# Two pre-norm graph layers: attention-propagated convolution, then score-weighted values

A Trainium2 kernel in Tile, and a series of changes to it. Each change is traced through the code, then its result is given.

The kernel handles 128 graphs in 64 pairs, with the 128 nodes on partitions and all five engines fed by one unrolled Python loop. `strassen0` and `strassen1` do the feature matmuls of the two layers as seven block products each in `ps_m` banks, while VectorE combines the partial results. Between those products the loop issues the next pair's attention weights, its transposes and an earlier pair's softmax through `steps` and `end`. Columns of per-node scores are spread along the free dimension by `spread_pair`, either with PE transposes or with a 32×32 VectorE transpose and a DRAM round trip. Semaphores and slots come from the tile framework: a tile takes a slot of its tag at its first write, after every reader of the slot's earlier tile.

## The reference

~~~python
import numpy as np
import jax
import jax.numpy as jnp
def _softmax(x, axis=-1):
    return jax.nn.softmax(x, axis=axis)
def _gelu(x):
    return jax.nn.gelu(x, approximate=True)
def _silu(x):
    return jax.nn.silu(x)
def _sigmoid(x):
    return jax.nn.sigmoid(x)
def _layernorm(x, axis=-1, eps=1e-5):
    m = jnp.mean(x, axis=axis, keepdims=True)
    v = jnp.var(x, axis=axis, keepdims=True)
    return (x - m) / jnp.sqrt(v + eps)
def _scatter_add(tgt, idx, src, axis=0):
    return tgt.at[idx].add(src)
def _segment_sum(src, seg, n):
    return jax.ops.segment_sum(src, seg, n)
kernel_name = 'mk_adj_preln_d2_adj_512_a450c2'
def setup_inputs(seed: int = 0):
    np.random.seed(seed)
    _w = jnp.asarray
    def _rec_inputs():
        import jax
        import jax.numpy as jnp
        _gk = jax.random.key(seed)
        x = -0.0002928 + 1 * jax.random.normal(jax.random.fold_in(_gk, 1), (128, 128, 512), jnp.float32)
        _a = jax.random.bernoulli(jax.random.fold_in(_gk, 2), 0.03125, (128, 128, 128))
        _a = jnp.logical_or(_a, jnp.swapaxes(_a, -1, -2))
        _a = jnp.logical_or(_a, jnp.eye(128, dtype=bool))
        _af = _a.astype(jnp.float32)
        _af = _af * jax.random.uniform(jax.random.fold_in(_gk, 3), (128, 128, 128), jnp.float32, 0.05, 1)
        adj = _af
        _nm = jnp.ones((128, 128), dtype=bool)
        nodemask = jnp.where(_nm, 1.0, 0.0).astype(jnp.float32)
        return x, adj, nodemask
    x, adj, nodemask = _rec_inputs()
    def _L0_gnn_setup():
        import jax, jax.numpy as jnp
        import numpy as np
        B, N, DIN, DOUT, K = (4, 2048, 512, 512, 3)
        key = jax.random.key(seed)
        ks = jax.random.split(key, 8)
        X = jax.random.normal(ks[0], (B, N, DIN), dtype=jnp.float32)
        A = jax.random.uniform(ks[1], (B, N, N), dtype=jnp.float32)
        Wv = jax.random.normal(ks[2], (DIN, DOUT), dtype=jnp.float32) * 0.02
        bv = jax.random.normal(ks[3], (DOUT,), dtype=jnp.float32) * 0.02
        aw = jax.random.normal(ks[4], (2 * DOUT, 1), dtype=jnp.float32) * 0.05
        ab = jax.random.normal(ks[5], (1,), dtype=jnp.float32) * 0.05
        Wk = jax.random.normal(ks[6], (K, DIN, DOUT), dtype=jnp.float32) * 0.02
        bk = jax.random.normal(ks[7], (K, DOUT), dtype=jnp.float32) * 0.02
        return {'X': X, 'A': A, 'Wv': Wv, 'bv': bv, 'aw': aw, 'ab': ab, 'Wk': Wk, 'bk': bk}
    _L0_gnn_all = _L0_gnn_setup()
    _L0_gnn_in = {k: v for k, v in _L0_gnn_all.items() if k in ('Wv', 'bv', 'aw', 'ab', 'Wk', 'bk', )}
    del _L0_gnn_all
    def _L1_gnn_setup():
        import jax, jax.numpy as jnp
        import numpy as np
        B, N, IN_DIM, ATT_DIM = (2, 8192, 512, 512)
        key = jax.random.key(seed)
        k1, k2, k3, k4 = jax.random.split(key, 4)
        X = jax.random.normal(k1, (B, N, IN_DIM), dtype=jnp.float32)
        adj = jax.random.uniform(k2, (B, N, N), dtype=jnp.float32)
        mask = jnp.ones((B, N), dtype=jnp.float32)
        Wqk = jax.random.normal(k3, (IN_DIM, 2 * ATT_DIM), dtype=jnp.float32) / np.sqrt(IN_DIM)
        Wv = jax.random.normal(k4, (IN_DIM, IN_DIM), dtype=jnp.float32) / np.sqrt(IN_DIM)
        return {'X': X, 'adj': adj, 'mask': mask, 'Wqk': Wqk, 'Wv': Wv}
    _L1_gnn_all = _L1_gnn_setup()
    _L1_gnn_in = {k: v for k, v in _L1_gnn_all.items() if k in ('Wqk', 'Wv', )}
    del _L1_gnn_all
    return {
        "x": x,
        "adj": adj,
        "nodemask": nodemask,
        "L0_gnn_Wv": _L0_gnn_in["Wv"],
        "L0_gnn_bv": _L0_gnn_in["bv"],
        "L0_gnn_aw": _L0_gnn_in["aw"],
        "L0_gnn_ab": _L0_gnn_in["ab"],
        "L0_gnn_Wk": _L0_gnn_in["Wk"],
        "L0_gnn_bk": _L0_gnn_in["bk"],
        "L1_gnn_Wqk": _L1_gnn_in["Wqk"],
        "L1_gnn_Wv": _L1_gnn_in["Wv"],
    }
def reference(x, adj, nodemask, L0_gnn_Wv, L0_gnn_bv, L0_gnn_aw, L0_gnn_ab, L0_gnn_Wk, L0_gnn_bk, L1_gnn_Wqk, L1_gnn_Wv):
    import jax
    import jax.numpy as jnp
    def _L0_gnn_ref(X, A, Wv, bv, aw, ab, Wk, bk):
        import jax, jax.numpy as jnp
        import numpy as np
        B, N, DIN, DOUT, K = (4, 2048, 512, 512, 3)
        d = Wv.shape[1]
        Xw = X @ Wv + bv
        sj = Xw @ aw[:d, 0]
        si = Xw @ aw[d:, 0]
        e = jax.nn.leaky_relu(sj[:, None, :] + si[:, :, None] + ab[0], negative_slope=0.2)
        alpha_matrix = A * jnp.exp(e)
        transition = alpha_matrix / (jnp.sum(alpha_matrix, axis=-1, keepdims=True) + 1e-12)
        H = jnp.zeros(X.shape[:-1] + (d,), dtype=X.dtype)
        Xk = X
        for k in range(Wk.shape[0]):
            H = H + Xk @ Wk[k] + bk[k]
            Xk = jnp.einsum('bij,bjd->bid', transition, Xk)
        return jax.nn.relu(H)
    def _L1_gnn_ref(X, adj, mask, Wqk, Wv):
        import jax, jax.numpy as jnp
        import numpy as np
        B, N, IN_DIM, ATT_DIM = (2, 8192, 512, 512)
        qk = X @ Wqk
        q, k = jnp.split(qk, 2, axis=-1)
        v = X @ Wv
        att_dim = q.shape[-1]
        inv_scale = 1.0 / jnp.sqrt(jnp.float32(att_dim))
        k_m = k * mask[:, :, None]
        agg = jnp.einsum('bij,bjd->bid', adj, k_m)
        w = inv_scale * mask * jnp.einsum('bid,bid->bi', q, agg)
        L = jax.nn.softmax(w, axis=1)[:, :, None] * v
        return L
    h = jnp.maximum(_layernorm(x, axis=-1), 0.0)
    x = x + _L0_gnn_ref(h, adj, L0_gnn_Wv, L0_gnn_bv, L0_gnn_aw, L0_gnn_ab, L0_gnn_Wk, L0_gnn_bk)
    h = jnp.maximum(_layernorm(x, axis=-1), 0.0)
    x = x + _L1_gnn_ref(h, adj, nodemask, L1_gnn_Wqk, L1_gnn_Wv)
    return x
~~~

## The kernel

This version passes the check below.

~~~python
from contextlib import ExitStack
import concourse.bass as bass
import concourse.tile as tile
from concourse import mybir
from concourse.masks import make_identity
from concourse._compat import with_exitstack
FP = mybir.dt.float32
AF = mybir.ActivationFunctionType
OP = mybir.AluOpType
AX = mybir.AxisListType
@with_exitstack
def kernel_body(
    ctx: ExitStack,
    tc: tile.TileContext,
    x: bass.AP,
    adj: bass.AP,
    nodemask: bass.AP,
    wv0: bass.AP,
    bv0: bass.AP,
    aw: bass.AP,
    ab: bass.AP,
    wk: bass.AP,
    bk: bass.AP,
    wqk: bass.AP,
    wv1: bass.AP,
    out: bass.AP,
):
    nc = tc.nc
    B, N, D = x.shape
    K = wk.shape[0]
    P = 128
    DC = D // P
    HC = DC // 2
    HD = D // 2
    G = 2
    S32 = 32
    Q = P // S32
    NP = B // G
    EPS = 1e-5
    assert N == P and B <= P and B % G == 0 and D == 4 * P and K == 3
    const = ctx.enter_context(tc.tile_pool(name="const", bufs=1))
    loads = ctx.enter_context(tc.tile_pool(name="loads", bufs=3))
    front = ctx.enter_context(tc.tile_pool(name="front", bufs=2))
    small = ctx.enter_context(tc.tile_pool(name="small", bufs=3))
    ps_m = ctx.enter_context(tc.tile_pool(name="ps_m", bufs=4, space=bass.MemoryType.PSUM))
    ps_t = ctx.enter_context(tc.tile_pool(name="ps_t", bufs=4, space=bass.MemoryType.PSUM))
    dram = ctx.enter_context(tc.tile_pool(name="dram", bufs=3, space=bass.MemoryType.DRAM))
    setup_ctx = ExitStack()
    setup = setup_ctx.enter_context(tc.tile_pool(name="setup", bufs=1))
    late = {}
    def bcast(ap, offset, n):
        return bass.AP(tensor=ap.tensor, offset=ap.offset + offset, ap=[[0, P], [1, n]])
    xg, ag, agb = {}, {}, {}
    def load(p):
        s = slice(p * G, (p + 1) * G)
        xg[p] = loads.tile([P, G, D], FP, name="xg")
        nc.sync.dma_start(xg[p], x[s].rearrange("b n d -> n b d"))
        ag[p] = loads.tile([P, G, N], FP, name="ag")
        nc.sync.dma_start(ag[p], adj[s].rearrange("b n m -> n b m"))
        agb[p] = loads.tile([P, G, Q, S32], FP, name="agb", bufs=2)
        v = adj[s].rearrange("g (q b) (c i) -> c b (g q) i", b=S32, i=S32)
        for c in range(Q):
            nc.gpsimd.dma_start(agb[p][c * S32:(c + 1) * S32].rearrange("p g q i -> p (g q) i"), v[c])
    nc.scalar.preload_act_table_set("natural_log_exp_and_others")
    load(0)
    e01 = setup.tile([P, HC, 2, HD], FP, name="e01")
    nm = setup.tile([B, N], FP, name="nm")
    ab_bc = setup.tile([P, 1], FP, name="ab_bc")
    wpool = setup_ctx.enter_context(tc.tile_pool(name="wpool", bufs=2))
    uctx = ExitStack()
    upool = uctx.enter_context(tc.tile_pool(name="upool", bufs=2))
    aw_bc = upool.tile([P, 2, D], FP, name="aw_bc", bufs=1)
    nc.sync.dma_start(aw_bc.rearrange("p a d -> p (a d)"), bcast(aw, 0, 2 * D))
    bv_bc = upool.tile([P, D], FP, name="bv_bc", bufs=1)
    ident = const.tile([P, P], FP, name="ident")
    make_identity(nc, ident)
    eps = const.tile([P, 1], FP, name="eps")
    nc.vector.memset(eps, EPS)
    def spread(dst, col):
        nc.tensor.transpose(dst, col.to_broadcast([P, P]), ident)
    def wqk_chunk(a, o):
        w = wpool.tile([P, DC, P], FP, name=f"w{a}")
        at = a * D + o * P
        nc.scalar.dma_start(w, wqk[:, at:at + P].rearrange("(c p) o -> p c o", p=P))
        return w
    wchunks = {o: [wqk_chunk(a, o) for a in range(2)] for o in range(2)}
    u_bc = const.tile([P, 2, D], FP, name="u_bc")
    ucol = small.tile([P, 2, DC], FP, name="ucol", bufs=1)
    ccol = small.tile([P, 2], FP, name="ccol", bufs=1)
    cz = const.tile([P, 1], FP, name="cz")
    maskT = const.tile([P, B], FP, name="maskT")
    wscale = const.tile([P, B], FP, name="wscale")
    def attention_weights():
        for c in range(DC):
            w = upool.tile([P, D], FP, name="wv0_sb")
            nc.sync.dma_start(w, wv0[c * P:(c + 1) * P])
            for a in range(2):
                junk = front.tile([P, D], FP, name="junk", bufs=1)
                nc.vector.scalar_tensor_tensor(junk, w, 1.0, aw_bc[:, a, :], op0=OP.mult,
                                               op1=OP.mult, accum_out=ucol[:, a, c:c + 1])
        nc.sync.dma_start(bv_bc, bcast(bv0, 0, D))
        nc.sync.dma_start(ab_bc, bcast(ab, 0, 1))
        nc.sync.dma_start(nm, nodemask)
        for a in range(2):
            pu = ps_t.tile([P, DC, P], FP, name="pt")
            for c in range(DC):
                spread(pu[:, c, :], ucol[:, a, c:c + 1])
            nc.scalar.copy(u_bc[:, a, :], pu.rearrange("p c i -> p (c i)"))
        for a in range(2):
            junk = front.tile([P, D], FP, name="junk", bufs=1)
            nc.vector.scalar_tensor_tensor(junk, bv_bc, 1.0, aw_bc[:, a, :],
                                           op0=OP.mult, op1=OP.mult, accum_out=ccol[:, a:a + 1])
        nc.vector.tensor_scalar(cz, ccol[:, 0:1], ccol[:, 1:2], ab_bc, op0=OP.add, op1=OP.add)
        pm = ps_t.tile([P, DC, P], FP, name="pt")
        nc.tensor.transpose(pm[:, 0, :B], nm, ident[:B, :B])
        nc.scalar.copy(maskT, pm[:, 0, :B])
        nc.scalar.activation(wscale, maskT, AF.Copy, scale=float(D) ** -0.5)
    def rows(dst, w, kh):
        for c in range(DC):
            at = c * P + kh * HC * S32
            nc.sync.dma_start(dst[c * S32:(c + 1) * S32],
                              w[at:at + HC * S32].rearrange("(f a) o -> a f o", a=S32))
    def block0(pool, name, kh, nh):
        t = pool.tile([P, K, HC, HD], FP, name=name)
        rows(t[:, 0], wk[0, :, nh * HD:(nh + 1) * HD], kh)
        for k in range(1, K):
            src = wk[k, kh * HD:(kh + 1) * HD, nh * HD:(nh + 1) * HD]
            nc.sync.dma_start(t[:, k], src.rearrange("(c p) o -> p c o", p=P))
        return t
    def combine(b11, b12, b21, b22, name, shape):
        t = [const.tile([P] + shape, FP, name=f"{name}{i}") for i in range(1, 5)]
        nc.vector.tensor_sub(t[0], b12, b11)
        nc.vector.tensor_sub(t[1], b22, t[0])
        nc.vector.tensor_sub(t[2], b22, b12)
        nc.vector.tensor_sub(t[3], b21, t[1])
        return dict(zip((5, 6, 7, 4, 1, 2, 3), t + [b11, b21, b22]))
    bsum = const.tile([P, D], FP, name="bsum")
    blocks0, right0 = {}, {}
    def stacked_weights():
        blocks0["b11"] = block0(const, "b11", 0, 0)
        blocks0["b12"] = block0(bpool, "b12", 0, 1)
        blocks0["b22"] = block0(const, "b22", 1, 1)
        blocks0["b21"] = block0(const, "b21", 1, 0)
        nc.sync.dma_start(bsum, bcast(bk, 0, D))
        for k in range(1, K):
            t = bpool.tile([P, D], FP, name="bk_bc")
            nc.sync.dma_start(t, bcast(bk, k * D, D))
            nc.vector.tensor_add(bsum, bsum, t)
    e = {(kh, nh): e01 if (kh, nh) == (0, 1) else
         const.tile([P, HC, 2, HD], FP, name=f"e{kh}{nh}") for kh in range(2) for nh in range(2)}
    right1 = {}
    def score_matrix():
        pm = [ps_m.tile([P, D], FP, name="pm") for _ in range(DC)]
        for o in range(DC):
            ws = wchunks.pop(o)
            wt = []
            for a in range(2):
                p = ps_t.tile([P, DC, P], FP, name="pt")
                for c in range(DC):
                    nc.tensor.transpose(p[:, c, :], ws[a][:, c, :], ident)
                t = wpool.tile([P, D], FP, name=f"wt{a}")
                if a:
                    nc.scalar.copy(t, p.rearrange("p c i -> p (c i)"))
                else:
                    nc.scalar.copy(t.rearrange("p (f c a) -> p f c a", f=Q, c=DC),
                                   p.rearrange("p c (f a) -> p f c a", f=Q))
                wt.append(t)
            if o + 2 < DC:
                wchunks[o + 2] = [wqk_chunk(a, o + 2) for a in range(2)]
            for c in range(DC):
                nc.tensor.matmul(pm[c], wt[0][:, c * P:(c + 1) * P], wt[1],
                                 start=(o == 0), stop=(o == DC - 1))
        for c in range(DC):
            for nh in range(2):
                nc.scalar.copy(e[c // HC, nh][:, c % HC, 0, :], pm[c][:, nh * HD:(nh + 1) * HD])
    def norm_relu(src, name, pool):
        mv = small.tile([P, G, 2], FP, name="mv")
        for j in range(G):
            st = small.tile([P, 6], FP, name="st")
            nc.vector.bn_stats(st, src[:, j, :])
            nc.vector.bn_aggr(mv[:, j, :], st)
        mean, var = mv[:, :, 0], mv[:, :, 1]
        r = small.tile([P, 6, G], FP, name="r")
        nc.scalar.activation(r[:, 0], var, AF.Ln, bias=eps)
        nc.scalar.activation(r[:, 1], r[:, 0], AF.Exp, scale=-0.5)
        nc.vector.tensor_mul(r[:, 2], r[:, 1], r[:, 1])
        nc.vector.scalar_tensor_tensor(r[:, 3], var, EPS, r[:, 2], op0=OP.add, op1=OP.mult)
        nc.vector.tensor_scalar(r[:, 4], r[:, 3], -0.5, 1.5, op0=OP.mult, op1=OP.add)
        rs = small.tile([P, 2, G], FP, name="rs")
        nc.vector.tensor_mul(rs[:, 0], r[:, 1], r[:, 4])
        nc.vector.scalar_tensor_tensor(rs[:, 1], mean, -1.0, rs[:, 0], op0=OP.mult, op1=OP.mult)
        h = pool.tile([P, G, D], FP, name=name)
        for j in range(G):
            nc.scalar.activation(h[:, j, :], src[:, j, :], AF.Relu,
                                 bias=rs[:, 1, j:j + 1], scale=rs[:, 0, j:j + 1])
        return h
    cols = [const.tile([P, S32], FP, name=f"col{i}") for i in range(6)]
    for t in cols:
        nc.gpsimd.memset(t, 0.0)
    H, HV, S, PZ, X, SX, AT, T, TT, X1, H2, X2, SX2 = ({} for _ in range(13))
    def norm0(p):
        if p + 1 < NP and p + 1 not in xg:
            load(p + 1)
        h = H[p] = norm_relu(xg[p], "h", front)
        HV[p] = by_blocks(h)
    def score_sums(p):
        h = H[p]
        s = S[p] = cols[p % 3]
        for j in range(G):
            for a in range(2):
                junk = front.tile([P, D], FP, name="junk", bufs=1)
                nc.vector.scalar_tensor_tensor(junk, h[:, j, :], 1.0, u_bc[:, a, :], op0=OP.mult,
                                               op1=OP.mult, accum_out=s[:, a * G + j:a * G + j + 1])
        PZ[p] = spread_pair(s, "pz", p > 0)
    def by_blocks(h):
        hd = dram.tile([G, P, D], FP, name="hd")
        nc.sync.dma_start(hd.rearrange("g n d -> n g d"), h)
        hv = front.tile([P, G, Q, P], FP, name="hv")
        v = hd.rearrange("g (q b) (c i) -> c b (g q) i", b=S32, i=P)
        for c in range(DC):
            nc.sync.dma_start(hv[c * S32:(c + 1) * S32].rearrange("p g q i -> p (g q) i"), v[c])
        return hv
    def transposed(hv, dst):
        for j in range(G):
            nc.vector.transpose(dst[:, j].rearrange("p f (n b) -> p f n b", n=Q),
                                hv[:, j].rearrange("p n (f a) -> p f n a", f=Q))
    def spread_pair(col, name, by_dma):
        if by_dma:
            t = small.tile([P, S32], FP, name=f"{name}t", bufs=1)
            nc.vector.transpose(t, col)
            d = dram.tile([G, Q, S32], FP, name=f"{name}d")
            for j in range(G):
                nc.gpsimd.dma_start(d[j], t[j::S32])
            dst = front.tile([P, G, N], FP, name=name, bufs=1)
            nc.gpsimd.dma_start(dst.rearrange("p g n -> p (g n)"), bcast(d, 0, G * N))
            return dst
        pz = ps_t.tile([P, DC, P], FP, name="pt")
        for j in range(G):
            spread(pz[:, j, :], col[:, j:j + 1])
        return pz[:, :G]
    def attention(p):
        a, s, pz = ag.pop(p), S.pop(p), PZ.pop(p)
        z = front.tile([P, G, N], FP, name="z", bufs=1)
        for j in range(G):
            nc.vector.tensor_scalar(z[:, j, :], pz[:, j, :], s[:, G + j:G + j + 1], cz, op0=OP.add, op1=OP.add)
        nc.vector.scalar_tensor_tensor(z, z, 0.2, z, op0=OP.mult, op1=OP.max)
        ex = z
        nc.scalar.activation(ex, z, AF.Exp)
        d = small.tile([P, 2, G], FP, name="d")
        for j in range(G):
            nc.vector.scalar_tensor_tensor(ex[:, j, :], ex[:, j, :], 1.0, a[:, j, :], op0=OP.mult,
                                           op1=OP.mult, accum_out=d[:, 0, j:j + 1])
        nc.vector.tensor_scalar(d[:, 0], d[:, 0], 1e-12, None, op0=OP.add)
        nc.vector.reciprocal(d[:, 1], d[:, 0])
        t = T[p] = front.tile([P, G, N], FP, name="t", bufs=1)
        for j in range(G):
            nc.vector.tensor_scalar(t[:, j, :], ex[:, j, :], d[:, 1, j:j + 1], None, op0=OP.mult)
        AT[p] = front.tile([P, G, N], FP, name="aT", bufs=3)
        nc.vector.transpose(AT[p].rearrange("p g n -> p (g n)"),
                            agb.pop(p).rearrange("p g q i -> p (g q i)"))
        for j in range(G):
            b = p * G + j
            nc.scalar.activation(AT[p][:, j, :], AT[p][:, j, :], AF.Copy, scale=maskT[:, b:b + 1])
    def t_transposed(p):
        t, tt = T.pop(p), front.tile([P, G, 2, N], FP, name="tt", bufs=1)
        pt = ps_t.tile([P, DC, P], FP, name="pt")
        for j in range(G):
            nc.tensor.transpose(pt[:, j, :], t[:, j, :], ident)
        nc.scalar.copy(tt[:, :, 0, :], pt[:, :G, :])
        pt = ps_t.tile([P, DC, P], FP, name="pt")
        for j in range(G):
            nc.tensor.matmul(pt[:, j, :], t[:, j, :], tt[:, j, 0, :], start=True, stop=True)
        nc.scalar.copy(tt[:, :, 1, :], pt[:, :G, :])
        TT[p] = tt
    def propagate(p):
        h, tt = H.pop(p), TT.pop(p)
        for j in range(G):
            for kh in range(2):
                pt = ps_t.tile([P, HC, 2, N], FP, name="pt")
                for c in range(HC):
                    at = (kh * HC + c) * P
                    nc.tensor.matmul(pt[:, c].rearrange("p k n -> p (k n)"), h[:, j, at:at + P],
                                     tt[:, j].rearrange("p k n -> p (k n)"), start=True, stop=True)
                nc.scalar.copy(X[p][:, 1:3, j, kh].rearrange("p k c n -> p c k n"), pt)
    def left_sums(a, pool, name, width):
        s = pool.tile([P, 4] + width, FP, name=name, bufs=1)
        nc.vector.tensor_add(s[:, 0], a[1, 0], a[1, 1])
        nc.vector.tensor_sub(s[:, 1], s[:, 0], a[0, 0])
        nc.vector.tensor_sub(s[:, 2], a[0, 0], a[1, 0])
        nc.vector.tensor_sub(s[:, 3], a[0, 1], s[:, 1])
        return dict(zip((5, 6, 7, 3, 1, 2, 4),
                        [s[:, 0], s[:, 1], s[:, 2], s[:, 3], a[0, 0], a[0, 1], a[1, 1]]))
    def products(left, right):
        def product(bank, i, first):
            _, n, m = left[i].shape
            chunks = [(k, c) for k in range(n) for c in range(m // P)]
            for at, (k, c) in enumerate(chunks):
                r = right[i][:, k, c]
                nc.tensor.matmul(bank[:, :r.shape[-1]], left[i][:, k, c * P:(c + 1) * P], r,
                                 start=(first and at == 0), stop=(at == len(chunks) - 1),
                                 skip_group_check=True)
        return product
    def prepare0(p):
        a = {(j, kh): X[p][:, :, j, kh].rearrange("p k c n -> p k (c n)")
             for j in range(G) for kh in range(2)}
        SX[p] = left_sums(a, front, "sx", [K, HD])
    def strassen0(p, steps):
        product = products(SX.pop(p), right0)
        X.pop(p)
        lo, hi = bsum[:, :HD], bsum[:, HD:]
        hb = X1[p] = front.tile([P, G, D], FP, name="x1", bufs=3)
        s = front.tile([P, 4, HD], FP, name="s0", bufs=1)
        ba, bb, bc = (ps_m.tile([P, D], FP, name="pm") for _ in range(3))
        a, b, c = ba[:, :HD], bb[:, :HD], bc[:, :HD]
        product(ba, 1, True)
        nc.vector.tensor_add(s[:, 0], a, hi)
        nc.vector.tensor_add(s[:, 1], a, lo)
        product(bb, 6, True)
        nc.vector.tensor_add(s[:, 2], b, s[:, 1])
        steps[0]()
        product(bc, 7, True)
        steps[1]()
        product(bb, 5, False)
        nc.vector.tensor_add(s[:, 3], b, s[:, 0])
        nc.vector.tensor_add(hb[:, 1, HD:], c, s[:, 3])
        steps[2]()
        product(ba, 2, False)
        nc.vector.tensor_add(hb[:, 0, :HD], a, lo)
        steps[3]()
        product(bb, 3, False)
        nc.vector.tensor_add(hb[:, 0, HD:], b, s[:, 0])
        product(bc, 4, False)
        nc.vector.tensor_add(hb[:, 1, :HD], c, s[:, 2])
        xs = xg.pop(p)
        for j in range(G):
            nc.vector.scalar_tensor_tensor(hb[:, j, :], hb[:, j, :], 0.0, xs[:, j, :],
                                           op0=OP.max, op1=OP.add)
    def strassen1(p, ahead):
        product = products(SX2.pop(p), R1)
        X2.pop(p)
        yv = late["p"].tile([P, G, 2, 2, HD], FP, name="yv")
        o = [[yv[:, j, nh].rearrange("p k d -> p (k d)") for nh in range(2)] for j in range(G)]
        s = late["p"].tile([P, 3, D], FP, name="s1")
        a, b, c = (ps_m.tile([P, D], FP, name="pm") for _ in range(3))
        product(a, 1, True)
        nc.scalar.copy(s[:, 0], a)
        product(b, 6, True)
        nc.vector.tensor_add(s[:, 1], b, s[:, 0])
        product(c, 7, True)
        product(b, 5, False)
        nc.vector.tensor_add(s[:, 2], b, s[:, 0])
        nc.vector.tensor_add(o[1][1], c, s[:, 2])
        if ahead < NP:
            score_sums(ahead)
        product(a, 2, False)
        nc.scalar.copy(o[0][0], a)
        product(b, 3, False)
        nc.vector.tensor_add(o[0][1], b, s[:, 0])
        product(c, 4, False)
        nc.vector.tensor_add(o[1][0], c, s[:, 1])
        return yv
    def aggregate(p, yv):
        h2, at = H2.pop(p), AT.pop(p)
        w = cols[3 + p % 3]
        for j in range(G):
            pa = ps_t.tile([P, D], FP, name="pt")
            nc.tensor.matmul(pa, at[:, j, :], h2[:, j, :], start=True, stop=True)
            junk = front.tile([P, D], FP, name="junk", bufs=1)
            b = p * G + j
            nc.vector.scalar_tensor_tensor(
                junk.rearrange("p (k d) -> p k d", k=2), pa.rearrange("p (k d) -> p k d", k=2),
                wscale[:, b:b + 1], yv[:, j, :, 0, :], op0=OP.mult, op1=OP.mult,
                accum_out=w[:, j:j + 1])
        return w
    def finish(p, yv, ws, pw):
        w = ws[:, :6 * G].rearrange("p (k g) -> p k g", g=G)
        nc.vector.tensor_reduce(w[:, 1], pw, AX.X, OP.max, negate=True)
        for j in range(G):
            ej = front.tile([P, N], FP, name="ej")
            nc.scalar.activation(ej, pw[:, j, :], AF.Exp, bias=w[:, 1, j:j + 1],
                                 accum_out=w[:, 2, j:j + 1])
        nc.vector.tensor_add(w[:, 3], w[:, 0], w[:, 1])
        nc.scalar.activation(w[:, 4], w[:, 3], AF.Exp)
        nc.vector.reciprocal(w[:, 5], w[:, 2])
        nc.vector.tensor_mul(w[:, 3], w[:, 4], w[:, 5])
        x1 = X1.pop(p)
        for j in range(G):
            o = x1[:, j, :].rearrange("p (k d) -> p k d", k=2)
            nc.vector.scalar_tensor_tensor(o, yv[:, j, :, 1, :], w[:, 3, j:j + 1], o,
                                           op0=OP.mult, op1=OP.add)
        nc.sync.dma_start(out[p * G:(p + 1) * G].rearrange("b n d -> n b d"), x1)
    def begin(p):
        X[p] = front.tile([P, K, G, 2, HC, N], FP, name="x")
        transposed(HV.pop(p), X[p][:, 0].rearrange("p j h c n -> p j (h c) n"))
    norm0(0)
    attention_weights()
    score_sums(0)
    attention(0)
    uctx.close()
    bpool = setup_ctx.enter_context(tc.tile_pool(name="bpool", bufs=1))
    score_matrix()
    stacked_weights()
    t_transposed(0)
    begin(0)
    propagate(0)
    prepare0(0)
    right0.update(combine(name="t", shape=[K, HC, HD], **blocks0))
    norm0(1)
    score_sums(1)
    for kh in range(2):
        for nh in range(2):
            rows(e[kh, nh][:, :, 1, :], wv1[:, nh * HD:(nh + 1) * HD], kh)
    R1 = None
    ends = []
    def end():
        while ends:
            finish(*ends.pop())
    for p in range(NP + 1):
        if p < NP:
            if p + 1 < NP:
                n = p + 1
                steps = (lambda: begin(n), lambda: attention(n), end, lambda: t_transposed(n))
            else:
                steps = (lambda: None, lambda: None, end, lambda: None)
            strassen0(p, steps)
            if p + 1 < NP:
                propagate(p + 1)
        else:
            end()
        if p == 0:
            right1.update(combine(e[0, 0], e[0, 1], e[1, 0], e[1, 1], "f", [HC, 2, HD]))
            setup_ctx.close()
            R1 = {i: t.rearrange("p (s c) k o -> p s c (k o)", s=1) for i, t in right1.items()}
            late["p"] = ctx.enter_context(tc.tile_pool(name="late", bufs=1))
        if p < NP:
            H2[p] = norm_relu(X1[p], "h2", late["p"])
            hv2 = by_blocks(H2[p])
        if p + 2 < NP:
            norm0(p + 2)
        if p > 0:
            yv = strassen1(p - 1, p + 2)
        elif p + 2 < NP:
            score_sums(p + 2)
        if p > 0:
            w = aggregate(p - 1, yv)
        if p + 1 < NP:
            prepare0(p + 1)
        if p > 0:
            ends.append((p - 1, yv, w, spread_pair(w, "pw", p < NP)))
        if p < NP:
            X2[p] = late["p"].tile([P, G, 2, HC, N], FP, name="x2")
            transposed(hv2, X2[p].rearrange("p j h c n -> p j (h c) n"))
            a = {(j, kh): X2[p][:, j, kh:kh + 1].rearrange("p k c n -> p k (c n)")
                 for j in range(G) for kh in range(2)}
            SX2[p] = left_sums(a, late["p"], "sx2", [1, HD])
    end()
_INS = ['x', 'adj', 'nodemask', 'L0_gnn_Wv', 'L0_gnn_bv', 'L0_gnn_aw', 'L0_gnn_ab', 'L0_gnn_Wk',
        'L0_gnn_bk', 'L1_gnn_Wqk', 'L1_gnn_Wv']
def kernel(**inputs):
    import numpy as _np
    import concourse.bacc as _bacc
    import concourse.tile as _tile
    from concourse import mybir as _mybir
    from concourse.bass_utils import run_bass_kernel_spmd as _run
    nc = _bacc.Bacc("TRN2", target_bir_lowering=False, num_devices=1)
    arrays, args = {}, []
    for name in _INS:
        a = _np.ascontiguousarray(inputs[name])
        arrays[f"in_{name}_dram"] = a
        args.append(nc.dram_tensor(f"in_{name}_dram", a.shape, _mybir.dt.from_np(a.dtype), kind="ExternalInput").ap())
    args.append(nc.dram_tensor("out_0_dram", inputs['x'].shape, _mybir.dt.float32, kind="ExternalOutput").ap())
    with _tile.TileContext(nc) as tc:
        kernel_body(tc, *args)
    r = _run(nc, [arrays], core_ids=[0])
    return r.results[0]["out_0_dram"]
~~~

## The check

Each version is built for the chip and then run in the instruction-level simulator with its race detector on. The run must end, and the outputs must be finite and agree with the reference within bounds. A version can fail by a data race (a PSUM bank conflict among them), a semaphore race, a deadlock, NaN or inf, wrong values, a read of memory that it has not written, or a refusal by the build. The simulator fills memory that was never written with NaN and refuses most reads of bytes that still belong to an earlier tile. Tile gives a tile its slot at its first write; tiles of one tag take their slots in the order in which the code first writes them, while other ready work may be reordered; a deadlock over slots is found when the kernel is built.

## Change 1, to the kernel above

~~~diff
--- before.py
+++ after.py
@@ -194,9 +194,6 @@
             nc.scalar.activation(h[:, j, :], src[:, j, :], AF.Relu,
                                  bias=rs[:, 1, j:j + 1], scale=rs[:, 0, j:j + 1])
         return h
-    cols = [const.tile([P, S32], FP, name=f"col{i}") for i in range(6)]
-    for t in cols:
-        nc.gpsimd.memset(t, 0.0)
     H, HV, S, PZ, X, SX, AT, T, TT, X1, H2, X2, SX2 = ({} for _ in range(13))
     def norm0(p):
         if p + 1 < NP and p + 1 not in xg:
@@ -205,7 +202,7 @@
         HV[p] = by_blocks(h)
     def score_sums(p):
         h = H[p]
-        s = S[p] = cols[p % 3]
+        s = S[p] = small.tile([P, S32], FP, name="s")
         for j in range(G):
             for a in range(2):
                 junk = front.tile([P, D], FP, name="junk", bufs=1)
@@ -252,7 +249,7 @@
                                            op1=OP.mult, accum_out=d[:, 0, j:j + 1])
         nc.vector.tensor_scalar(d[:, 0], d[:, 0], 1e-12, None, op0=OP.add)
         nc.vector.reciprocal(d[:, 1], d[:, 0])
-        t = T[p] = front.tile([P, G, N], FP, name="t", bufs=1)
+        t = T[p] = front.tile([P, G, N], FP, name="t")
         for j in range(G):
             nc.vector.tensor_scalar(t[:, j, :], ex[:, j, :], d[:, 1, j:j + 1], None, op0=OP.mult)
         AT[p] = front.tile([P, G, N], FP, name="aT", bufs=3)
@@ -262,7 +259,7 @@
             b = p * G + j
             nc.scalar.activation(AT[p][:, j, :], AT[p][:, j, :], AF.Copy, scale=maskT[:, b:b + 1])
     def t_transposed(p):
-        t, tt = T.pop(p), front.tile([P, G, 2, N], FP, name="tt", bufs=1)
+        t, tt = T.pop(p), front.tile([P, G, 2, N], FP, name="tt")
         pt = ps_t.tile([P, DC, P], FP, name="pt")
         for j in range(G):
             nc.tensor.transpose(pt[:, j, :], t[:, j, :], ident)
@@ -319,14 +316,12 @@
         nc.vector.tensor_add(s[:, 2], b, s[:, 1])
         steps[0]()
         product(bc, 7, True)
-        steps[1]()
         product(bb, 5, False)
         nc.vector.tensor_add(s[:, 3], b, s[:, 0])
         nc.vector.tensor_add(hb[:, 1, HD:], c, s[:, 3])
-        steps[2]()
+        steps[1]()
         product(ba, 2, False)
         nc.vector.tensor_add(hb[:, 0, :HD], a, lo)
-        steps[3]()
         product(bb, 3, False)
         nc.vector.tensor_add(hb[:, 0, HD:], b, s[:, 0])
         product(bc, 4, False)
@@ -361,7 +356,7 @@
         return yv
     def aggregate(p, yv):
         h2, at = H2.pop(p), AT.pop(p)
-        w = cols[3 + p % 3]
+        w = small.tile([P, S32], FP, name="w")
         for j in range(G):
             pa = ps_t.tile([P, D], FP, name="pt")
             nc.tensor.matmul(pa, at[:, j, :], h2[:, j, :], start=True, stop=True)
@@ -419,9 +414,9 @@
         if p < NP:
             if p + 1 < NP:
                 n = p + 1
-                steps = (lambda: begin(n), lambda: attention(n), end, lambda: t_transposed(n))
+                steps = (lambda: (begin(n), attention(n)), lambda: (t_transposed(n), end()))
             else:
-                steps = (lambda: None, lambda: None, end, lambda: None)
+                steps = (lambda: None, end)
             strassen0(p, steps)
             if p + 1 < NP:
                 propagate(p + 1)
~~~

The change replaces the zeroed `cols` tiles with fresh `small` tiles `s` and `w`, lets `t` and `tt` take the default two buffers of `front`, and folds the four steps of `strassen0` into two. Two things are to be checked: whether every column that `spread_pair` transposes has been written in its tile, and whether the enlarged `front` fits in SBUF beside the other open pools.

`score_sums` writes `s` only through `accum_out=s[:, a * G + j:a * G + j + 1]`, which covers columns 0 to 3 of 32. `aggregate` writes columns 0 and 1 of `w`. On its DMA path `spread_pair` runs `nc.vector.transpose(t, col)` over all 32 columns, so 28 columns of `s` and 30 of `w` are read unwritten. Only the simulator's rule is broken there, since `t[j::S32]` picks rows 0 and 1 of each block. That fault needs a run, and the build comes first.

Each pool takes, per tag, its buffers times the tile bytes in 32 B units. Without `cols`, `const` takes 77.56 KiB. `loads` takes 17, `small` with `s` and `w` 1.63, `setup` 4.53 and `wpool` 16. `front` grows from 80 to 83: 1 for `t` and 2 for `tt`. That is 199.72 KiB when `upool` opens with 4 + 2 + 2×2 = 10.

The sum is 209.72 KiB. The Trainium skill, page "SBUF — State Buffer", leaves about 208 KiB usable, so `upool` cannot be placed.

Verdict: the build refuses it.

Result: the version was refused by the build.

~~~text
ValueError: Not enough space for pool "upool" with 10 kb per partition, max_allocated=0 in MemoryType.SB. There was 8.125 kb per partition left
  Pool allocated at kernel.py:71
  line 468, in kernel: kernel_body(tc, *args)
~~~

## Change 2, to the kernel above

~~~diff
--- before.py
+++ after.py
@@ -194,9 +194,6 @@
             nc.scalar.activation(h[:, j, :], src[:, j, :], AF.Relu,
                                  bias=rs[:, 1, j:j + 1], scale=rs[:, 0, j:j + 1])
         return h
-    cols = [const.tile([P, S32], FP, name=f"col{i}") for i in range(6)]
-    for t in cols:
-        nc.gpsimd.memset(t, 0.0)
     H, HV, S, PZ, X, SX, AT, T, TT, X1, H2, X2, SX2 = ({} for _ in range(13))
     def norm0(p):
         if p + 1 < NP and p + 1 not in xg:
@@ -205,7 +202,7 @@
         HV[p] = by_blocks(h)
     def score_sums(p):
         h = H[p]
-        s = S[p] = cols[p % 3]
+        s = S[p] = small.tile([P, S32], FP, name="s")
         for j in range(G):
             for a in range(2):
                 junk = front.tile([P, D], FP, name="junk", bufs=1)
@@ -262,7 +259,7 @@
             b = p * G + j
             nc.scalar.activation(AT[p][:, j, :], AT[p][:, j, :], AF.Copy, scale=maskT[:, b:b + 1])
     def t_transposed(p):
-        t, tt = T.pop(p), front.tile([P, G, 2, N], FP, name="tt", bufs=1)
+        t, tt = T.pop(p), front.tile([P, G, 2, N], FP, name="tt")
         pt = ps_t.tile([P, DC, P], FP, name="pt")
         for j in range(G):
             nc.tensor.transpose(pt[:, j, :], t[:, j, :], ident)
@@ -319,14 +316,12 @@
         nc.vector.tensor_add(s[:, 2], b, s[:, 1])
         steps[0]()
         product(bc, 7, True)
-        steps[1]()
         product(bb, 5, False)
         nc.vector.tensor_add(s[:, 3], b, s[:, 0])
         nc.vector.tensor_add(hb[:, 1, HD:], c, s[:, 3])
-        steps[2]()
+        steps[1]()
         product(ba, 2, False)
         nc.vector.tensor_add(hb[:, 0, :HD], a, lo)
-        steps[3]()
         product(bb, 3, False)
         nc.vector.tensor_add(hb[:, 0, HD:], b, s[:, 0])
         product(bc, 4, False)
@@ -361,7 +356,7 @@
         return yv
     def aggregate(p, yv):
         h2, at = H2.pop(p), AT.pop(p)
-        w = cols[3 + p % 3]
+        w = small.tile([P, S32], FP, name="w")
         for j in range(G):
             pa = ps_t.tile([P, D], FP, name="pt")
             nc.tensor.matmul(pa, at[:, j, :], h2[:, j, :], start=True, stop=True)
@@ -419,9 +414,9 @@
         if p < NP:
             if p + 1 < NP:
                 n = p + 1
-                steps = (lambda: begin(n), lambda: attention(n), end, lambda: t_transposed(n))
+                steps = (lambda: (begin(n), attention(n)), lambda: (t_transposed(n), end()))
             else:
-                steps = (lambda: None, lambda: None, end, lambda: None)
+                steps = (lambda: None, end)
             strassen0(p, steps)
             if p + 1 < NP:
                 propagate(p + 1)
~~~

The change replaces the zeroed `cols` tiles with fresh `small` tiles `s` and `w`, gives `tt` the default two buffers, and regroups the four steps of `strassen0` into two. Two things are to be checked: whether `begin`, `attention`, `t_transposed` and `end` still precede every use of what they produce, and whether all 32 columns that `spread_pair` transposes hold data written to that tile.

`steps[0]()` runs `begin(n)` and `attention(n)`; `steps[1]()` runs `t_transposed(n)`, then `end()`. `T[n]` is therefore written before it is popped. `TT[n]` and `X[n]` exist when `propagate(p + 1)` follows `strassen0`, and `end` precedes the next `strassen1`. The regrouping holds.

`score_sums` fills columns 0 to 3 of `s`, and `aggregate` columns 0 and 1 of `w`, while `nc.vector.transpose(t, col)` reads 32. This is a fault, though only under the simulator's rule: `t[j::S32]` uses two rows per block. It needs a run, and the build is refused earlier.

Space decides. `cols` gave back 6 × 128 B and `s` and `w` take the same in `small`, so the net growth is the second 2 KiB `tt`. `const` 77.56, `loads` 17, `front` 82, `small` 1.63, `setup` 4.53 and `wpool` 16 make 198.72 KiB. `upool` needs 10 more: `aw_bc` 4, `bv_bc` 2, `wv0_sb` 2×2. The total of 208.72 exceeds the 208 KiB that the Trainium skill's page "SBUF — State Buffer" leaves, and `upool` finds no room.

Verdict: the build refuses it.

Result: the version was refused by the build.

~~~text
ValueError: Not enough space for pool "upool" with 10 kb per partition, max_allocated=0 in MemoryType.SB. There was 9.125 kb per partition left
  Pool allocated at kernel.py:71
  line 468, in kernel: kernel_body(tc, *args)
~~~

## Change 3, to the kernel above

~~~diff
--- before.py
+++ after.py
@@ -319,14 +319,12 @@
         nc.vector.tensor_add(s[:, 2], b, s[:, 1])
         steps[0]()
         product(bc, 7, True)
-        steps[1]()
         product(bb, 5, False)
         nc.vector.tensor_add(s[:, 3], b, s[:, 0])
         nc.vector.tensor_add(hb[:, 1, HD:], c, s[:, 3])
-        steps[2]()
+        steps[1]()
         product(ba, 2, False)
         nc.vector.tensor_add(hb[:, 0, :HD], a, lo)
-        steps[3]()
         product(bb, 3, False)
         nc.vector.tensor_add(hb[:, 0, HD:], b, s[:, 0])
         product(bc, 4, False)
@@ -419,9 +417,9 @@
         if p < NP:
             if p + 1 < NP:
                 n = p + 1
-                steps = (lambda: begin(n), lambda: attention(n), end, lambda: t_transposed(n))
+                steps = (lambda: (begin(n), attention(n)), lambda: (t_transposed(n), end()))
             else:
-                steps = (lambda: None, lambda: None, end, lambda: None)
+                steps = (lambda: None, end)
             strassen0(p, steps)
             if p + 1 < NP:
                 propagate(p + 1)
~~~

The change regroups the four steps of `strassen0` into two, so that `attention(n)` follows `begin(n)` ahead of product 7 and `end` follows `t_transposed(n)` ahead of product 2. Two things are to be checked: whether `finish` still reads `yv` and `pw` before their single slots are written again, and whether the moved PE and vector work leaves every `ps_t` and `front` slot obtainable in code order.

`strassen1` fills the one `yv` slot, and `spread_pair` fills the one `pw` slot at the end of iteration `p`; both enter `ends`. In iteration `p + 1`, `steps[1]()` calls `end` inside `strassen0`, ahead of that iteration's `strassen1` and `spread_pair`. At `p = NP - 1` the pair `(lambda: None, end)` calls it at the same index, and at `p = NP` the loop calls `end()` before `strassen1`. `finish` therefore reads both before they are rewritten.

`attention(n)` with `n >= 1` takes no PSUM, since `pz` is in SBUF and is next written by `score_sums(n + 1)`, after `strassen0`. Its `aT` takes the slot of `AT[n - 3]`, which `aggregate` used in iteration `n - 2`. The single `t` is consumed by `t_transposed(n)` in the same call, and the single `tt` by `propagate(n)` right after it.

The two `pt` tiles of `t_transposed` are each emptied by `nc.scalar.copy`; the products use only `ps_m`. When `finish(p - 2)` runs, `x1` holds pairs `p - 2`, `p - 1` and `p`, exactly three slots.

Verdict: it passes the check.

Result: the version passed the check.

## Change 4, on top of change 3

~~~diff
--- before.py
+++ after.py
@@ -252,7 +252,7 @@
                                            op1=OP.mult, accum_out=d[:, 0, j:j + 1])
         nc.vector.tensor_scalar(d[:, 0], d[:, 0], 1e-12, None, op0=OP.add)
         nc.vector.reciprocal(d[:, 1], d[:, 0])
-        t = T[p] = front.tile([P, G, N], FP, name="t", bufs=1)
+        t = T[p] = front.tile([P, G, N], FP, name="t")
         for j in range(G):
             nc.vector.tensor_scalar(t[:, j, :], ex[:, j, :], d[:, 1, j:j + 1], None, op0=OP.mult)
         AT[p] = front.tile([P, G, N], FP, name="aT", bufs=3)
~~~

The change drops `bufs=1` from the tile `t` in `attention`, so that it takes the two buffers of `front`. Two things are to be checked: whether the additional slot fits in SBUF at every point where `setup`, `upool`, `bpool` or `late` is open, and whether each `T[p]` is read by `t_transposed` before its slot is written again.

`t` is `[P, G, N]` in fp32, 1 KiB per partition, so `front` goes from 80 to 81 KiB. The fullest moment is the opening of `upool`: `const` 78.31, `loads` 17, `front` 81, `small` 0.88, `setup` 4.53, `wpool` 16 and `upool` 10 add up to 207.72 KiB. The Trainium skill's page "SBUF — State Buffer" gives 224 − 16 = 208. `bpool` takes 8 KiB after `uctx.close()`, which makes 205.72. `late` takes 26 KiB after `setup_ctx.close()`, which makes 203.19. The slot fits at every point.

`T[0]` is written by `attention(0)` and read by `t_transposed(0)` before the loop. For later pairs `attention(n)` is in `steps[0]` and `t_transposed(n)` in `steps[1]` of one `strassen0` call. The readers are the PE transposes and the matmuls with `t[:, j, :]` as stationary operand.

With two slots, `T[n + 2]` is the next tile in the slot of `T[n]`. Its first write comes two iterations after those readers and waits for them, and they need nothing that `T[n + 2]` produces. Each `T[p]` is read intact.

Verdict: it passes the check.

Result: the version passed the check.

## Change 5, on top of change 3

~~~diff
--- before.py
+++ after.py
@@ -238,9 +238,9 @@
         for j in range(G):
             spread(pz[:, j, :], col[:, j:j + 1])
         return pz[:, :G]
-    def attention(p):
+    def attention(p, room):
         a, s, pz = ag.pop(p), S.pop(p), PZ.pop(p)
-        z = front.tile([P, G, N], FP, name="z", bufs=1)
+        z = room.rearrange("p (g n) -> p g n", g=G)
         for j in range(G):
             nc.vector.tensor_scalar(z[:, j, :], pz[:, j, :], s[:, G + j:G + j + 1], cz, op0=OP.add, op1=OP.add)
         nc.vector.scalar_tensor_tensor(z, z, 0.2, z, op0=OP.mult, op1=OP.max)
@@ -319,10 +319,12 @@
         nc.vector.tensor_add(s[:, 2], b, s[:, 1])
         steps[0]()
         product(bc, 7, True)
+        steps[1](s[:, 1])
         product(bb, 5, False)
         nc.vector.tensor_add(s[:, 3], b, s[:, 0])
         nc.vector.tensor_add(hb[:, 1, HD:], c, s[:, 3])
-        steps[1]()
+        steps[2]()
+        end(s[:, 3, :G])
         product(ba, 2, False)
         nc.vector.tensor_add(hb[:, 0, :HD], a, lo)
         product(bb, 3, False)
@@ -345,6 +347,7 @@
         product(b, 6, True)
         nc.vector.tensor_add(s[:, 1], b, s[:, 0])
         product(c, 7, True)
+        agg = [aggregate(p, 0)]
         product(b, 5, False)
         nc.vector.tensor_add(s[:, 2], b, s[:, 0])
         nc.vector.tensor_add(o[1][1], c, s[:, 2])
@@ -352,32 +355,35 @@
             score_sums(ahead)
         product(a, 2, False)
         nc.scalar.copy(o[0][0], a)
+        agg.append(aggregate(p, 1))
+        H2.pop(p), AT.pop(p)
         product(b, 3, False)
         nc.vector.tensor_add(o[0][1], b, s[:, 0])
         product(c, 4, False)
         nc.vector.tensor_add(o[1][0], c, s[:, 1])
-        return yv
-    def aggregate(p, yv):
-        h2, at = H2.pop(p), AT.pop(p)
+        return yv, scores(p, yv, agg)
+    def aggregate(p, j):
+        pa = ps_t.tile([P, D], FP, name="pt")
+        nc.tensor.matmul(pa, AT[p][:, j, :], H2[p][:, j, :], start=True, stop=True)
+        return pa
+    def scores(p, yv, agg):
         w = cols[3 + p % 3]
         for j in range(G):
-            pa = ps_t.tile([P, D], FP, name="pt")
-            nc.tensor.matmul(pa, at[:, j, :], h2[:, j, :], start=True, stop=True)
             junk = front.tile([P, D], FP, name="junk", bufs=1)
             b = p * G + j
             nc.vector.scalar_tensor_tensor(
-                junk.rearrange("p (k d) -> p k d", k=2), pa.rearrange("p (k d) -> p k d", k=2),
+                junk.rearrange("p (k d) -> p k d", k=2), agg[j].rearrange("p (k d) -> p k d", k=2),
                 wscale[:, b:b + 1], yv[:, j, :, 0, :], op0=OP.mult, op1=OP.mult,
                 accum_out=w[:, j:j + 1])
         return w
-    def finish(p, yv, ws, pw):
+    def finish(peak, p, yv, ws, pw):
         w = ws[:, :6 * G].rearrange("p (k g) -> p k g", g=G)
-        nc.vector.tensor_reduce(w[:, 1], pw, AX.X, OP.max, negate=True)
+        nc.vector.tensor_reduce(peak, pw, AX.X, OP.max, negate=True)
         for j in range(G):
             ej = front.tile([P, N], FP, name="ej")
-            nc.scalar.activation(ej, pw[:, j, :], AF.Exp, bias=w[:, 1, j:j + 1],
+            nc.scalar.activation(ej, pw[:, j, :], AF.Exp, bias=peak[:, j:j + 1],
                                  accum_out=w[:, 2, j:j + 1])
-        nc.vector.tensor_add(w[:, 3], w[:, 0], w[:, 1])
+        nc.vector.tensor_add(w[:, 3], w[:, 0], peak)
         nc.scalar.activation(w[:, 4], w[:, 3], AF.Exp)
         nc.vector.reciprocal(w[:, 5], w[:, 2])
         nc.vector.tensor_mul(w[:, 3], w[:, 4], w[:, 5])
@@ -393,7 +399,7 @@
     norm0(0)
     attention_weights()
     score_sums(0)
-    attention(0)
+    attention(0, front.tile([P, D], FP, name="junk", bufs=1)[:, :G * N])
     uctx.close()
     bpool = setup_ctx.enter_context(tc.tile_pool(name="bpool", bufs=1))
     score_matrix()
@@ -410,16 +416,16 @@
             rows(e[kh, nh][:, :, 1, :], wv1[:, nh * HD:(nh + 1) * HD], kh)
     R1 = None
     ends = []
-    def end():
+    def end(peak=None):
         while ends:
-            finish(*ends.pop())
+            finish(small.tile([P, G], FP, name="peak") if peak is None else peak, *ends.pop())
     for p in range(NP + 1):
         if p < NP:
             if p + 1 < NP:
                 n = p + 1
-                steps = (lambda: (begin(n), attention(n)), lambda: (t_transposed(n), end()))
+                steps = (lambda: begin(n), lambda room: attention(n, room), lambda: t_transposed(n))
             else:
-                steps = (lambda: None, end)
+                steps = (lambda *_: None,) * 3
             strassen0(p, steps)
             if p + 1 < NP:
                 propagate(p + 1)
@@ -436,11 +442,9 @@
         if p + 2 < NP:
             norm0(p + 2)
         if p > 0:
-            yv = strassen1(p - 1, p + 2)
+            yv, w = strassen1(p - 1, p + 2)
         elif p + 2 < NP:
             score_sums(p + 2)
-        if p > 0:
-            w = aggregate(p - 1, yv)
         if p + 1 < NP:
             prepare0(p + 1)
         if p > 0:
~~~

The change places `z` and the negated maximum `peak` in parts of `s0`, uses `junk` for the first `z`, splits the steps again, and issues the `aggregate` matmuls inside `strassen1`. Two things are to be checked: whether `s[:, 1]` and `s[:, 3]` have no remaining reader when handed over, and whether the `pt` tiles held until `scores` leave `ps_t` enough slots.

In `strassen0`, `s[:, 1]` is read once, by `nc.vector.tensor_add(s[:, 2], b, s[:, 1])`, ahead of `steps[1](s[:, 1])`. The later adds read `s[:, 0]`, `s[:, 2]` and `s[:, 3]`. The room has 256 values, which is `G * N`. `s[:, 3]` is last read by the add into `hb[:, 1, HD:]`, directly before `steps[2]()` and `end(s[:, 3, :G])`. `finish` writes and reads `peak` within itself, so the next `s0` waits only for earlier code. For the first `z`, `attention` takes no other `junk`, and the next one is in `score_sums(1)`. No handed-over region has a reader left.

`aggregate(p, 0)` and `aggregate(p, 1)` each hold one 2 KiB `pt` until `scores`, two of four slots. In between, the products write `ps_m`, and `score_sums(ahead)` has `ahead >= 3`, so `spread_pair` takes its DMA path without a `pt`. The four `pt` tiles of `propagate` come earlier in code and are freed by `nc.scalar.copy`. At `p = NP` the PE spread takes a `pt` after `scores`. The slots suffice.

Verdict: it passes the check.

Result: the version passed the check.

## Change 6, on top of change 3

~~~diff
--- before.py
+++ after.py
@@ -194,9 +194,6 @@
             nc.scalar.activation(h[:, j, :], src[:, j, :], AF.Relu,
                                  bias=rs[:, 1, j:j + 1], scale=rs[:, 0, j:j + 1])
         return h
-    cols = [const.tile([P, S32], FP, name=f"col{i}") for i in range(6)]
-    for t in cols:
-        nc.gpsimd.memset(t, 0.0)
     H, HV, S, PZ, X, SX, AT, T, TT, X1, H2, X2, SX2 = ({} for _ in range(13))
     def norm0(p):
         if p + 1 < NP and p + 1 not in xg:
@@ -205,7 +202,7 @@
         HV[p] = by_blocks(h)
     def score_sums(p):
         h = H[p]
-        s = S[p] = cols[p % 3]
+        s = S[p] = small.tile([P, S32], FP, name="s")
         for j in range(G):
             for a in range(2):
                 junk = front.tile([P, D], FP, name="junk", bufs=1)
@@ -359,7 +356,7 @@
         return yv
     def aggregate(p, yv):
         h2, at = H2.pop(p), AT.pop(p)
-        w = cols[3 + p % 3]
+        w = small.tile([P, S32], FP, name="w")
         for j in range(G):
             pa = ps_t.tile([P, D], FP, name="pt")
             nc.tensor.matmul(pa, at[:, j, :], h2[:, j, :], start=True, stop=True)
~~~

The change removes the six zeroed `cols` tiles and allocates `s` in `score_sums` and `w` in `aggregate` from `small` instead. Two things are to be checked: whether the three slots of each tag outlast the readers in `attention` and `finish`, and whether every column read by the transpose in `spread_pair` has been written in the tile it is given.

`attention(n)` is the last reader of `s` for pair `n`, and `score_sums(n + 1)` stands after it in the code, both before the loop and inside it. `w` is made by `aggregate` in iteration `p` and used by `finish` inside the next `strassen0` (for the last two pairs from a plain `end()`), before any later `aggregate`. One tile per tag is live, so three slots outlast the readers. The 6 × 128 B leave `const` and return in `small`.

The four `accum_out` targets in `score_sums` are columns 0 to 3 of the 32 in `s`, and no memset covers the rest. For pair 0, `spread` reads columns 0 and 1 only. `score_sums(1)` passes `p > 0`, and `nc.vector.transpose(t, col)` reads columns 4 to 31 unwritten, which the simulator refuses.

`w` has the same fault in columns 2 to 31. It is met later: its `pa` follows the `pt` tiles of `t_transposed(1)`, which need this transpose through `T[1]`. A chip would not be harmed, because `t[j::S32]` takes rows 0 and 1 of each block.

Verdict: it reads memory that it has not written, or goes out of bounds.

Result: the version read memory that it had not written, or went out of bounds.

~~~text
RuntimeError: Attempt to read data for sbuf tensor s_444 (id: 98) accessed memory that's partially uninitialized
~~~

## Change 7, on top of change 3

~~~diff
--- before.py
+++ after.py
@@ -205,7 +205,7 @@
         HV[p] = by_blocks(h)
     def score_sums(p):
         h = H[p]
-        s = S[p] = cols[p % 3]
+        s = S[p] = small.tile([P, S32], FP, name="s")
         for j in range(G):
             for a in range(2):
                 junk = front.tile([P, D], FP, name="junk", bufs=1)
~~~

The change allocates `s` in `score_sums` as a new `small` tile on each call, instead of taking one of the zeroed `cols`, while `w` keeps its `cols` tile. Two things are to be checked: whether `nc.vector.transpose(t, col)` reads only written bytes of `s`, and whether each `s` keeps its slot until `attention` has read its columns.

`score_sums` writes `s` through `accum_out=s[:, a * G + j:a * G + j + 1]`. With `a` and `j` each 0 or 1, that is columns 0, 1, 2 and 3 of `[P, S32]`. The loop `for t in cols:` still zeroes six tiles, but `s` is no longer one of them. For pair 0 the flag in `spread_pair(s, "pz", p > 0)` is false, and `spread` reads columns 0 and 1, both written. Pair 1 calls it with `p > 0` true, and `nc.vector.transpose(t, col)` takes the whole tile, 32 columns. Columns 4 to 31 of that new tile have no writer, so 28 of 32 are read unwritten and the simulator refuses the read of `s`.

The lifetime is sound. `S.pop(p)` in `attention` is the last use of a tile, and `score_sums(n + 1)` stands after `attention(n)` everywhere, so three slots never run short.

Only the simulator's rule is broken. The 32×32 transpose puts columns 4 to 31 into rows 4 to 31 of each block, and `t[j::S32]` reads rows 0 and 1. The run still ends at `score_sums(1)`.

Verdict: it reads memory that it has not written, or goes out of bounds.

Result: the version read memory that it had not written, or went out of bounds.

~~~text
RuntimeError: Attempt to read data for sbuf tensor s_456 (id: 104) accessed memory that's partially uninitialized
~~~

## Change 8, on top of change 3

~~~diff
--- before.py
+++ after.py
@@ -359,7 +359,7 @@
         return yv
     def aggregate(p, yv):
         h2, at = H2.pop(p), AT.pop(p)
-        w = cols[3 + p % 3]
+        w = small.tile([P, S32], FP, name="w")
         for j in range(G):
             pa = ps_t.tile([P, D], FP, name="pt")
             nc.tensor.matmul(pa, at[:, j, :], h2[:, j, :], start=True, stop=True)
~~~

The change allocates `w` in `aggregate` as a new `small` tile on each call, instead of taking one of the zeroed `cols`, while `s` keeps its `cols` tile. Two things are to be checked: whether `w` keeps its slot until `finish` has used it, and whether the columns of `w` that `spread_pair` transposes have all been written by then.

`aggregate(p - 1, yv)` makes `w` in iteration `p`, and the tuple in `ends` keeps it for `finish`, which runs inside `strassen0` of iteration `p + 1`, or from a plain `end()` for the last two pairs. Any later `aggregate` stands after that call. One `w` is live at a time against three slots of `small`, so the slot lasts.

Before `spread_pair(w, "pw", p < NP)` the only writes to `w` are `accum_out=w[:, j:j + 1]` for `j` in 0..1, columns 0 and 1. `finish` fills columns 2 to 11, but only after it has read `pw`, which the transpose produces; columns 12 to 31 have no writer at all. In iteration 1, `p < NP` is true, so `nc.vector.transpose(t, col)` reads all 32 columns of the first `w`. Thirty of them are unwritten, and the simulator refuses the read.

`s` is still one of the zeroed `cols`, so the earlier transposes in `score_sums` read written bytes. On a chip the stray columns would land in rows 2 to 31 of each 32-row block, and `t[j::S32]` picks rows 0 and 1. Only the simulator's rule is broken, at this first transpose of `w`.

Verdict: it reads memory that it has not written, or goes out of bounds.

Result: the version read memory that it had not written, or went out of bounds.

~~~text
RuntimeError: Attempt to read data for sbuf tensor w_895 (id: 180) accessed memory that's partially uninitialized
~~~
